# A change to a kernel

A Trainium2 kernel in raw Bass. Each change is traced through the code before it is run; then its result is given, and at the end why.

## The inputs

From the reference program:

~~~python
kernel_name = 'mk_gnn_resnorm_d4_gnn_r16_a76f2f'
~~~

The reference program's inputs, by name, type and shape:

~~~text
x: float32 [6250, 256]
src: int32 [100000]
dst: int32 [100000]
edge_attr_128: float32 [100000, 128]
edge_weight: float32 [100000]
L0_gnn_W: float32 [256, 256]
L0_gnn_b: float32 [256]
L1_gnn_W1: float32 [256, 256]
L1_gnn_b1: float32 [256]
L1_gnn_W2: float32 [256, 256]
L1_gnn_b2: float32 [256]
L1_gnn_eps: float32 []
L1_gnn_gamma: float32 [256]
L1_gnn_beta: float32 [256]
L2_gnn_eps: float32 [1]
L2_gnn_W1: float32 [256, 256]
L2_gnn_b1: float32 [256]
L2_gnn_g1: float32 [256]
L2_gnn_be1: float32 [256]
L2_gnn_W2: float32 [256, 256]
L2_gnn_b2: float32 [256]
L2_gnn_g2: float32 [256]
L2_gnn_be2: float32 [256]
L3_gnn_w_W: float32 [256, 256]
L3_gnn_w_b: float32 [256]
L3_gnn_ew_W: float32 [128, 256]
L3_gnn_ew_b: float32 [256]
L3_gnn_a_W: float32 [768, 1]
L3_gnn_a_b: float32 [1]
~~~

## The kernel

This version passes the check below. Parts that the changes do not touch are left out, as marked.

~~~python
from contextlib import ExitStack
import concourse.bass as bass
from concourse import mybir
P = 128
ALU = mybir.AluOpType
ACT = mybir.ActivationFunctionType
F32 = mybir.dt.float32
I32 = mybir.dt.int32
BF16 = mybir.dt.bfloat16
F32R = mybir.dt.float32r
U8 = mybir.dt.uint8
AX_X = mybir.AxisListType.X
N_NODES = 6250
N_EDGES = 100000
D = 256
D_EDGE = 128
KC = D // P
T = -(-N_NODES // P)
LAST = N_NODES - (T - 1) * P
NPAD = T * P
COLS = 784
EP = N_EDGES // COLS
TAIL = N_EDGES - EP * COLS
EVEN = EP // 16 * 16
SLOPE = 0.2
LN_EPS = 1e-5
BN_EPS = 1e-5
G = 8
RG = 4
R = G * RG
BIN = 16
FULL = BIN * P
SLOTS = T * BIN
SUMS = SLOTS + T
GROUPS = SLOTS // G
ROUNDS = (T - 1) // 2
PADS = T * FULL - N_EDGES
MOST_SLOTS = (N_EDGES + T * (P - 1)) // P
ITERS = -(-MOST_SLOTS // R)
SLOTS3 = ITERS * R
GROUPS3 = SLOTS3 // G
# ... lines 42 to 47 stand in the diff
NO_EDGE = -100000.0
PAD_STEP = 9
assert PAD_STEP * (5 * P - 1) < N_NODES
UC = 7
CH = SLOTS // UC
CB = T // UC
RS = 3
WS = 2 * D
RINGS = (RS, RS, RG, RG3)
assert PADS >= 0 and CH <= P and CH % BIN == 0 and GROUPS % RG == 2 and 2 * G == BIN and R == 2 * BIN
WB = BIN + 1
# ... lines 59 to 66 left out
AR = 4
MARKED = 31
MARKED_END = 40
# ... lines 70 to 75 left out
BIG = 1e30
FLOOR = -1e20
HW = D + 1
SB = 4
NB = -(-T // SB)
NJ = -(-T // 2)
JOB_LAG = 3
# ... lines 83 to 89 left out
ROW_BINS = [list(range(6, T, 2)), *[[6 + 3 * n for n in range(14)]] * 3]
# ... lines 91 to 100 left out
ROW_SLOTS = [[row_slot(b) for b in bins] for bins in ROW_BINS]
# ... lines 102 to 105 left out
def wait(eng, sem, n):
    if not isinstance(n, int) or n > 0:
        eng.wait_ge(sem, n)
def rounds(eng, n, body, first=True):
# ... lines 110 to 151 left out
def work_of(w):
    b, i = divmod(w, WB)
    return (b, i) if b < T - 1 else (b, i + 1)
def work_slot(w):
    b, i = work_of(w)
    return b * BIN + max(i - 1, 0)
def last_work(s):
    b, i = divmod(s, BIN)
    return b * WB + i + (1 if b < T - 1 else 0)
def work_at(w):
    b, i = work_of(w)
    return b * WB + i
def slots_of(g):
    return work_slot(g * G), work_slot(g * G + G - 1) + 1
def first_fills(g):
    lo, hi = slots_of(g)
    new = lo // G if g == 0 else (slots_of(g - 1)[1] - 1) // G + 1
# ... lines 169 to 174 stand in the diff
    n = g % RINGS[layer]
    before = sum(gathers_in(i, h) for i in range(layer) if n < RINGS[i] for h in range(n, GROUPS, RINGS[i]))
    return before + sum(gathers_in(layer, h) for h in range(n, g + 1, RINGS[layer]))
def ring_place(layer, g):
    return (g + 1) % RS if layer < 2 else g % RG
# ... lines 180 to 182 left out
def last_round(i):
    return isinstance(i, int) and i == SITERS - 1
# ... lines 185 to 197 left out
def each_batch(body, first=0, end=NB):
    for b in range(first, end):
        body(b, b % 2, min(SB, T - b * SB))
def gnn_program(nc, a, out):
    with ExitStack() as ctx:
# ... lines 203 to 207 left out
        def two_names(name, shape):
            with nc.sbuf_tensor(name, shape, F32) as whole:
                pass
            return whole, sb(name + "_parts", shape, F32R)
        X = sb("X", [P, T, D])
        ACC = sb("ACC", [P, T * D])
# ... lines 214 to 216 left out
        tile_src = sb("tile_src", [P, SUMS + 1], I32)
# ... lines 218 to 224 left out
        W = sb("W", [P, 2 * KC, D])
        bc = sb("bc", [P, 3, D])
        ewW = sb("ewW", [P, D])
        xT, xT_parts = two_names("xT", [P, 2, KC, SB * P])
        z1 = sb("z1", [P, SB * D])
        ident = sb("ident", [P, P])
        iota = sb("iota", [P, P])
        ones = sb("ones", [P, P])
        before = sb("before", [P, P])
        bias16 = sb("bias16", [P, 2, D], BF16)
        ones16 = sb("ones16", [P, P], BF16)
# ... lines 236 to 245 left out
        token = sb("token", [P, 1])
        lane_no = sb("lane_no", [P, 1])
        att = sb("att", [P, 5, G])
        corr = sb("corr", [P, 2, G])
        rsum = sb("rsum", [P, 2, G])
# ... lines 251 to 264 left out
        ring_3 = ZT[:, o:].rearrange("p (s w) -> p s w", w=HW)
        o = 0
        logit = ZT[:, o:o + G * P].rearrange("p (s e) -> p s e", e=P)
# ... lines 268 to 270 left out
        sel = xT[:, :, :, :].rearrange("p q k n -> p q (k n)")[:, :, 0:G * P].rearrange("p b (s e) -> p b s e", e=P)
# ... lines 272 to 310 left out
        Xf = X[:, :, :].rearrange("p t d -> p (t d)")
# ... lines 312 to 333 left out
        def row_home(layer, q):
            if layer < 2:
                return wide_parts[:, q * SLOTS3:q * SLOTS3 + WS + 2]
            if layer == 2:
                return ZT[:, q * HW:q * HW + D + 1]
            return (ZT[:, 2 * G * P:2 * G * P + HW], W[:, 0:2, :].rearrange("p k d -> p (k d)")[:, 0:HW])[q]
# ... lines 340 to 342 left out
        LW = 1 + G
        place_row = slot_no
        line_sign = wide[:, 2 * SLOTS3:3 * SLOTS3]
        line_c = flat_dst[:, 0:GROUPS3 * 2 * G].rearrange("p (g l j) -> p g l j", l=2, j=G)
# ... lines 347 to 352 left out
        run_lines, sum_lines = [[lines(2 * LW + G) for q in range(2)] for i in range(2)]
        corr_lines = [lines(2 * LW) for q in range(2)]
        line_diff, line_prev, line_bias = [lines(2 * G).rearrange("p (l j) -> p l j", l=2) for i in range(3)]
        total_weight, ended = lines(T), lines(2)
        assert o <= 3 * SLOTS3 + 2
# ... lines 358 to 363 stand in the diff
            return pair[g % 2][:, G:G + 2 * LW]
        def leaving(pair, g):
            return pair[(g + 1) % 2][:, 0:2 * LW]
        bin_tile = [tile[:, 0:SUMS].rearrange("p (b i) -> p b i", i=BIN + 1) for tile in (tile_src, tile_dst)]
        table_at = [flat_dst[:, 400:400 + SUMS], z1[:, 128:128 + SUMS]]
# ... lines 369 to 376 left out
        ps = ctx.enter_context(nc.psum_tensor("ps", [P, 8, 512], F32))
# ... lines 378 to 385 left out
        def y_pair(j, i):
            bank = 6 if isinstance(j, int) and j >= NJ - 2 else 5
            return ps[:, bank, i * D:(i + 1) * D]
        def slot_sum(j):
# ... lines 390 to 395 stand in the diff
            return psf[:, (4 + 2 * q) * 512:(4 + 2 * q) * 512 + G * P]
        names = """units_known list_in list_psum listed cross_ready chain_psum
          bin_psum bins_ready order_known branch_chain split_chain scat2_ready token2 edge_part split_ready w_ready weighed one_ready
          keys_compared start_psum placed place_psum place_known src_in pool_set bucket_ready marked step_ready rank_step pay_set tables_ready bias_split job_in acc_zeroed
          scaled mask_part run_done prefix_out ew_psum lin_ready consts
# ... lines 401 to 410 left out
        sem = {n: ctx.enter_context(nc.semaphore(n)) for n in names.split()}
# ... lines 412 to 418 left out
        rows_in = [[ctx.enter_context(nc.semaphore(f"rows_in{i}_{q}")) for q in range(2)] for i in range(4)]
# ... lines 420 to 435 left out
        def rows_landed(layer, s):
            at = ROW_SLOTS[layer].index(s)
            return rows_in[layer][at % 2], 16 * P * (at // 2 + 1)
# ... lines 439 to 448 left out
        def tiles(view, b, nt):
# ... lines 450 to 458 left out
        def own_tiles(eng, which, at, most=T - 1):
# ... lines 460 to 479 left out
        def rows_free(eng, layer, at):
            if at >= 2:
                eng.wait_ge(sem["summed"], row_slot_summed(layer, ROW_SLOTS[layer][at - 2]))
# ... lines 483 to 487 left out
            if layer == 2:
                eng.wait_ge(sem["summed"], 2 * SUMS)
# ... lines 490 to 512 left out
            load_row(key[1], a["dst"], sem["keys_in"])
# ... lines 514 to 532 left out
                firsts = bass.AP(a["dst"].tensor, a["dst"].offset, [[COLS, P], [1, 1]])
# ... lines 534 to 709 left out
                    pool.wait_ge(sem["summed"], last * G + G + (last * G + G) // BIN)
# ... lines 711 to 714 left out
                pool.wait_ge(sem["sel_ready"], 3 * GROUPS)
# ... lines 716 to 729 left out
                wait(pool, sem["summed"], layer * SUMS)
# ... lines 731 to 747 left out
                        pool.wait_ge(sem["summed"], layer * SUMS + (last_work(used) + 1 if layer == 3 else used + used // BIN + 2))
# ... lines 749 to 772 left out
        def _(act):
# ... lines 774 to 954 left out
            def weigh(r, k):
                g, q = group_of(r, k), k % 2
                wait(act, sem["one_ready"], g + 1)
                wait(act, sem["summed"], sums_until(2, r, k - 1))
                for j in range(G):
                    nc.scalar.activation(sel[:, q, j, :], other[:, j, :], ACT.Copy,
                                         scale=meta_src[:, bass.ds(g * G + j, 1), 2:3].rearrange("p o f -> p (o f)")).then_inc(sem["weighed"], 1)
                act.wait_ge(sem["weighed"], g * G + G)
                act.sem_inc(sem["scaled"], 1)
                act.sem_inc(sem["sel_ready"], 1)
# ... lines 965 to 989 left out
            def bn_relu_0(b, q, nt):
                rows = tiles(acc3, b, nt).rearrange("p t d -> p (t d)")
                for m in range(KC):
                    n = min(nt, 2) * P
                    part = rows.rearrange("p (g k n) -> p g k n", k=KC, n=n)[:, :, m, :]
                    nc.scalar.activation(zt(b, m, nt * P).rearrange("p (g n) -> p g n", n=n), part, ACT.Relu,
                                         bias=mv[:, m, 6:7], scale=mv[:, m, 5:6]).then_inc(sem["bn_applied"], 1)
            def bn_relu_1(b, q, nt):
                for m in range(KC):
                    part = zt(b, m, nt * P)
                    nc.scalar.activation(part, part, ACT.Relu, bias=mv[:, m, 6:7],
                                         scale=mv[:, m, 5:6]).then_inc(sem["bn_applied"], 1)
# ... lines 1002 to 1011 left out
            def normalize_3(b, q, nt):
                wait(act, ln_ready[3], b + 1)
                act.sem_inc(sem["act_may"], 1)
                for j in range(nt):
                    t = b * SB + j
                    one = slice(t, t + 1) if isinstance(t, int) else bass.ds(t, 1)
# ... lines 1018 to 1026 left out
            def relu_rows(b, q, nt):
                wait(act, sem["y_psum"], b + (YB[3] + 1))
                nc.scalar.activation(tiles(ht, b, nt)[:, :, 0:D], node_rows_psum(nt), ACT.Relu,
                                     scale=1.0 - SLOPE).then_inc(sem["h_relu"], 1)
# ... lines 1031 to 1038 left out
            def mask_logits(g):
                wait(act, sem["ne_ready"], g * G + G)
                wait(act, sem["ev_ready"], g + 1)
                wait(act, sem["t_psum"], g)
                for j in range(G):
                    at = work_slot(g * G + j) - work_slot(g * G)
                    nc.scalar.activation(logit[:, j, :], other[:, j, :], ACT.Identity, scale=-BIG,
                                         bias=ev[:, at:at + 1]).then_inc(sem["mask_part"], 1)
                act.wait_ge(sem["mask_part"], g * G + G)
                act.sem_inc(sem["mask_logit"], 1)
# ... lines 1049 to 1055 stand in the diff
                    nc.scalar.activation(probT[:, j, :], att_bank(q)[:, j * P:(j + 1) * P], ACT.Exp,
                                         bias=bias[:, q, j:j + 1], accum_out=rsum[:, q, j:j + 1]).then_inc(sem["probT_ready"], 1)
            def copy_probs(g, q):
                wait(act, sem["summed"], g * G + (3 * SUMS - G))
                for h in range(2):
                    wait(act, sem["p_psum"], g * 2 + (h + 1))
                    nc.scalar.copy(sel[:, q, h * HALF:(h + 1) * HALF, :].rearrange("p s e -> p (s e)"),
                                   att_bank(q)[:, h * HALF * P:(h + 1) * HALF * P]).then_inc(sem["sel_ready"], 1)
            def scale(j):
# ... lines 1065 to 1070 left out
            root_4 = root_job(4)
            def normalize_out(j):
                act.wait_ge(ln_ready[4], j + 1)
                act.sem_inc(sem["act_may"], 1)
                for i in range(in_job(j)):
                    row = place(X, j, i)
                    ins = nc.scalar.activation(row, row, ACT.Identity, scale=job_norms(4)[:, i, 10:11],
                                               bias=job_norms(4)[:, i, 11:12])
                ins.then_inc(sem["rows_done"], 1)
            def attend_round(i):
                last = isinstance(i, int) and i == ITERS - 1
                inside = not isinstance(i, int) or i >= JOB_LAG
                for k in range(RG):
                    g = i * RG + k
                    if not last or k + 1 < RG:
                        exponentials(g + 1, (k + 1) % 2)
                    if not last or k + 1 < RG:
# ... lines 1088 to 1105 stand in the diff
            root_4(NJ - 2)
            normalize_out(NJ - 2)
            root_4(NJ - 1)
            normalize_out(NJ - 1)
        @block.tensor
        def _(pe):
# ... lines 1112 to 1118 left out
            def order_tiles(n):
# ... lines 1120 to 1123 left out
                nc.tensor.transpose(ps[0:T, 7, 200:200 + P], row_key, ident[:, :]).then_inc(sem["endT_psum"], 1)
# ... lines 1125 to 1147 left out
            def turn_list(n):
                for c in (UC, *range(UC)):
                    pe.wait_ge(fetched[c], 16 * (n + 1))
                    m = T if c == UC else CH
                    bank, at = list_home(n, c)
                    for f in range((4, 2)[n]):
                        mm = nc.tensor.transpose(ps[:, bank, at + f * m:at + (f + 1) * m], unit_rows[n][0:m, c, :, f], ident[0:m, 0:m])
                    mm.then_inc(sem["list_psum"], 1)
            def columns_out(b, q, nt, rhs, w0, batch0):
                wait(pe, sem["z_sbuf"], 2 * batch0 + max(b - 1, 0) * 2)
                for m in range(KC):
                    for k in range(KC):
                        mm = nc.tensor.matmul(ps[:, 4 + 2 * q + m, 0:nt * P], W[:, w0 + k, m * P:(m + 1) * P], rhs(k),
                                              start=(k == 0), stop=(k == KC - 1))
                mm.then_inc(sem["z_psum"], 1)
# ... lines 1163 to 1168 left out
            mm.then_inc(sem["wT_psum"], 1)
            pe.wait_ge(sem["wT_ready"], 1)
            def first_columns(j):
# ... lines 1172 to 1176 left out
                mm.then_inc(sem["xT_psum"], 1)
            def first_rows(j):
# ... lines 1179 to 1184 left out
                mm.then_inc(sem["y_psum"], 1)
# ... lines 1186 to 1188 left out
            mm.then_inc(sem["ew_psum"], 1)
# ... lines 1190 to 1196 left out
            mm.then_inc(sem["ew_psum"], 1)
            counts(0)
            def turn_attr(i, u):
# ... lines 1200 to 1204 left out
                mm.then_inc(sem["attrT_psum"], 1)
            def edge_z(i, u):
# ... lines 1207 to 1209 left out
                for j in range(EC):
                    o = ps[:, 2 + 2 * q + j // 2, (j % 2) * D:(j % 2 + 1) * D]
                    nc.tensor.matmul(o, ones16[:, :], bias16[:, 1, :], start=True, stop=False)
                    mm = nc.tensor.matmul(o, attrT[:, u % 4, j * P:(j + 1) * P], ewW[:, :], start=False, stop=True)
                mm.then_inc(sem["ez_psum"], 1)
# ... lines 1215 to 1242 left out
            def add_parts(o, chosen, parts):
                for i, part in enumerate(parts):
                    mm = nc.tensor.matmul(o, chosen, part, start=(i == 0), stop=(i == len(parts) - 1))
                return mm
            def slot_sums(layer, r, k):
                g, n = group_of(r, k), sums_until(layer, r, k)
                first = 1 if k % 2 == 0 else 0
                wait(pe, *ring_filled(layer, r, k))
                wait(pe, sem["sel_ready"], g + (layer * GROUPS + 1))
                if first:
                    wait(pe, sem["cross_ready"], bin_of(r, k) + (layer * T + 1))
                    wait(pe, sem["added"], n - BIN)
                    add_parts(cross_sum, sel_x_parts[:, :] if layer < 2 else sel_x[:, :], ring_slot(layer, r, k, 0)).then_inc(sem["summed"], 1)
                for j in range(G):
                    if j % 2 == 0:
                        wait(pe, sem["added"], n + j - (G - 2))
                    chosen = (sel_parts if layer < 2 else sel)[:, k % 2, j, :]
                    parts = ring_slot(layer, r, k, j)
                    if g * G + j in ROW_SLOTS[layer]:
# ... lines 1262 to 1283 stand in the diff
            for r in range(-1, ROUNDS):
                sums_round(r)
            pe.wait_ge(sem["added"], SUMS)
            turn_list(1)
            def turn_pair(layer, j):
                wait(pe, sem["job_in"], JB[layer] + j + 1)
                pe.wait_ge(sem["xT_sbuf"], XS[layer] + j)
                for k in range(KC):
                    for i in range(in_job(j)):
                        mm = nc.tensor.transpose(ps[:, 4, k * D + i * P:k * D + (i + 1) * P],
                                                 acc3[:, 2 * j + i, k * P:(k + 1) * P], ident[:, :])
                mm.then_inc(sem["xT_psum"], 1)
            def columns_pair(layer, j):
# ... lines 1297 to 1301 left out
                for m in range(KC):
                    for k in range(KC):
                        mm = nc.tensor.matmul(ps[:, 5, m * D:m * D + n], W[:, k, m * P:(m + 1) * P],
                                              job_xT[layer][:, k * D:k * D + n], start=(k == 0), stop=(k == KC - 1))
                mm.then_inc(sem["z_psum"], 1)
            def rows_pair(j):
# ... lines 1308 to 1310 left out
                for i in range(in_job(j)):
                    o = y_pair(j, i)
                    nc.tensor.matmul(o, ones16[:, :], bias16[:, 0, :], start=True, stop=False)
                    for k in range(KC):
                        mm = nc.tensor.matmul(o, job_z[:, k * D + i * P:k * D + (i + 1) * P], W[:, KC + k, :], start=False,
                                              stop=(k == KC - 1))
                mm.then_inc(sem["y_psum"], 1)
# ... lines 1318 to 1349 left out
            pe.wait_ge(sem["added"], 3 * SUMS)
# ... lines 1351 to 1354 left out
            def turn_back(b, q, nt):
                pe.wait_ge(sem["bn_applied"], (NB + b + 1) * KC)
                wait(pe, sem["back_used"], b - 1)
                for j in range(nt):
                    for k in range(KC):
                        c = (j % 2) * D + k * P
                        src = zt(b, k, nt * P)[:, j * P:(j + 1) * P]
                        mm = nc.tensor.transpose(ps[:, 2 * q + j // 2, c:c + P], src, ident[:, :])
                mm.then_inc(sem["back_psum"], 1)
            def node_columns(b, q, nt):
                pe.wait_ge(sem["rows_done"], b + (ROWS[2] + 1))
                pe.wait_ge(sem["xT_sbuf"], b * 2 + XS[3])
                for k in range(KC):
                    for j in range(nt):
                        mm = nc.tensor.transpose(ps[:, 4 + k, j * P:(j + 1) * P],
                                                 acc3[:, b * SB + j, k * P:(k + 1) * P], ident[:, :])
                mm.then_inc(sem["xT_psum"], 1)
            def node_rows(b, q, nt):
# ... lines 1373 to 1378 left out
                for j in range(nt):
                    nc.tensor.matmul(y[:, j, :], ones16[:, :], bias16[:, 0, :], start=True, stop=False)
                    for k in range(KC):
                        mm = nc.tensor.matmul(y[:, j, :], xT[:, q, k, j * P:(j + 1) * P], W[:, k, :], start=False,
                                              stop=(k == KC - 1))
                mm.then_inc(sem["y_psum"], 1)
# ... lines 1385 to 1390 left out
            nc.tensor.transpose(ps[0:T, 6, 0:P], s1[:, :], ident[:, :]).then_inc(sem["c_psum"], 1)
            pe.wait_ge(sem["c_ready"], 1)
            h = SLOTS3 // 2
            for j in range(2):
# ... lines 1395 to 1406 stand in the diff
                        wait(pe, sem["probT_ready"], g * G + (j + HALF))
                    mm = nc.tensor.transpose(att_bank(q)[:, j * P:(j + 1) * P], probT[:, j, :], ident[:, :])
                    if j % HALF == HALF - 1:
# ... lines 1410 to 1427 stand in the diff
            chain = {"dve_chain": 0, "branch_chain": 0}
            linked = ["dve_chain"]
            def link(ins):
                n = linked[0]
                chain[n] += 1
                ins.then_inc(sem[n], 1)
                dve.wait_ge(sem[n], chain[n])
# ... lines 1435 to 1452 left out
            def tile_counts(n, which):
# ... lines 1454 to 1464 left out
                if n == 0:
                    with dve.Fori(0, MARKED) as b:
                        v.tensor_scalar(mask[:, bass.ds(b, 1), :].rearrange("p o c -> p (o c)"), bucket,
                                        iota[:, bass.ds(b, 1)], None, ALU.is_equal, ALU.add,
                                        accum_out=small[:, which, bass.ds(b, 1)]).then_inc(sem["counted"], 1)
# ... lines 1470 to 1513 left out
            def order_tiles(n):
# ... lines 1515 to 1604 left out
                v.tensor_scalar(table_at[n][:, 25 * BIN:SLOTS], halves[1][0], float(P), None, ALU.mult).then_inc(sem["tables_ready"], 1)
# ... lines 1606 to 1616 left out
            def take_list(n):
# ... lines 1618 to 1622 left out
                for c in range(UC):
                    dve.wait_ge(sem["list_psum"], n * (UC + 1) + c + 2)
                    bank, at = list_home(n, c)
                    found = ps[:, bank, at:at + fields * CH].rearrange("p (f s) -> p f s", f=fields)
# ... lines 1627 to 1635 left out
                    v.tensor_tensor(into[:, slots, 1], found[:, 1, :], table_at[n][:, slots], ALU.subtract).then_inc(sem["listed"], 1)
# ... lines 1637 to 1651 left out
            def line_rows():
                tiles = bin_tile[0]
# ... lines 1654 to 1666 left out
                for i in range(2):
                    link(v.tensor_tensor(giver_reset[:, i, :], line_no, own_line[:, 1 - i, :], ALU.mult))
                whole = (T - 1) * WB
                signs = line_sign[:, 0:whole].rearrange("p (b i) -> p b i", i=WB)
                link(v.tensor_tensor(signs, tiles[:, 0:T - 1, :], tiles[:, 0:T - 1, 1:2].to_broadcast([P, T - 1, WB]), ALU.is_equal))
                giver = own_line[:, 0, 0:T - 1].rearrange("p (b o) -> p b o", o=1).to_broadcast([P, T - 1, WB])
                link(v.tensor_tensor(signs, signs, giver, ALU.not_equal))
                link(v.tensor_scalar(line_sign[:, 0:whole], line_sign[:, 0:whole], 2.0, -1.0, ALU.mult, ALU.add))
                link(v.tensor_scalar(line_sign[:, whole:], own_line[:, 1, T - 1:T].to_broadcast([P, BIN]), 2.0, -1.0, ALU.mult, ALU.add))
# ... lines 1676 to 1681 stand in the diff
                h = GROUPS3 // 2
                for j in range(2):
                    dve.wait_ge(sem["c_psum"], 2 + j)
                    sign = line_sign[:, j * h * G:(j + 1) * h * G].rearrange("p (g j) -> p g j", j=G)
                    own = ps[:, 4 + j, 0:h * G].rearrange("p (g j) -> p g j", j=G)
# ... lines 1687 to 1692 stand in the diff
                for i in range(2):
                    o = i * LW + 1
                    own, giver = [row[:, i, 0:T - 1].rearrange("p (m u) -> p m u", u=G) for row in (own_reset, giver_reset)]
                    v.tensor_copy(wide_bins[:, :, o:o + G * step - step + 1:step], giver)
                    v.tensor_copy(wide_bins[:, :, o + 1:o + 1 + (G - 1) * step - step + 1:step], own[:, :, 0:G - 1])
                    v.tensor_copy(wide_bins[:, :, o + (2 * G - 1) * 2 * LW], own[:, :, G - 1])
                    v.tensor_copy(line_reset[:, GROUPS3 - 2, o:o + 1], own_reset[:, i, T - 1:T])
                    v.memset(line_reset[:, :, i * LW], -BIG)
                v.memset(by_line(entering(run_lines, 0), 0, 1), FLOOR)
# ... lines 1702 to 1753 left out
            def first_low(j):
                n = in_job(j)
                dve.wait_ge(sem["parts_hi"], j + 1)
                v.tensor_tensor(split_rows[:, 0:n, D:WS], ps[:, 6, 0:n * D].rearrange("p (t d) -> p t d", d=D),
                                split_rows[:, 0:n, 0:D], ALU.subtract).then_inc(sem["y_used"], 1)
# ... lines 1759 to 1794 left out
                    wait(dve, sem["summed"], sums_until(layer, r, k - 1))
# ... lines 1796 to 1803 left out
                        wait(dve, sem["summed"], sums_until(2, r, k - 1))
# ... lines 1805 to 1807 left out
            def registers(tiles, at, n):
                _, found = nc.values_load_multi_w_load_instructions(
                    tiles[0:1, bass.ds(at, n)], engines=(mybir.EngineType.DVE,), min_val=0,
                    max_val=(T - 1) * D, skip_runtime_bounds_check_because="a slot's tile is one of T")
                return found
# ... lines 1813 to 1820 left out
                    wait(dve, sem["summed"], n + 1)
                    wait(dve, sem["added"], n)
                    v.tensor_tensor(dst, cross_sum, dst, ALU.add).then_inc(sem["added"], 1)
# ... lines 1824 to 1826 left out
                        wait(dve, sem["summed"], n + first + slot_done(j, j))
                    wait(dve, sem["added"], n + first + j)
                    v.tensor_tensor(dst, slot_sum(j), dst, ALU.add).then_inc(sem["added"], 1)
# ... lines 1830 to 1848 left out
                dve.wait_ge(sem["added"], (layer + 1) * SUMS)
# ... lines 1850 to 1981 left out
            for which, (g, be) in enumerate(((G1, BE1), (G2, BE2))):
# ... lines 1983 to 1998 left out
                v.tensor_tensor(mv[:, :, 6], col[:, be:be + 2], mv[:, :, 7], ALU.subtract).then_inc(sem["bn_scale"], 1)
# ... lines 2000 to 2042 left out
            def edge_values(g):
                for h in first_fills(g):
                    dve.wait_ge(*ring_filled_3(h))
                lo, hi = slots_of(g)
                wait(dve, sem["mask_part"], g * G)
                alone = [s for s in range(lo, hi) if s in ROW_SLOTS[3]]
                turns = sorted({lo, hi, min(hi, lo // R3 * R3 + R3), *alone, *[s + 1 for s in alone]})
                for s0, s1_ in zip(turns, turns[1:]):
                    theirs = ring_3[:, s0 % R3:s0 % R3 + s1_ - s0, D]
                    if s0 in alone:
                        dve.wait_ge(*rows_landed(3, s0))
                        theirs = row_home(3, ROW_SLOTS[3].index(s0) % 2)[:, D:HW]
                    ins = v.tensor_tensor(ev[:, s0 - lo:s1_ - lo], theirs, meta_src[:, s0:s1_, 3], ALU.add)
                ins.then_inc(sem["ev_ready"], 1)
                for j in range(G):
                    b, i = work_of(g * G + j)
# ... lines 2059 to 2065 stand in the diff
                now = by_line(ends_at, 1, LW)
                if s > 0:
                    wait(dve, sem["max_ready"], g * MAX_STEPS + s)
                if s == 0:
                    wait(dve, sem["t_psum"], g + 1)
                    v.tensor_reduce(att[:, 1, :], att_bank(q).rearrange("p (s e) -> p s e", e=P), AX_X,
                                    ALU.max).then_inc(sem["max_ready"], 1)
                elif s == 1:
                    both = att[:, 1:2, :].to_broadcast([P, 2, G])
                    v.scalar_tensor_tensor(by_line(entering(run_lines, g), 1, LW), both, FLOOR, line_c[:, g, :, :], ALU.max,
                                           ALU.add).then_inc(sem["max_ready"], 1)
                elif s == 2:
# ... lines 2078 to 2087 stand in the diff
            def end_bins(g):
                for b in bin_ended(g):
                    w = last_work(b * BIN + BIN - 1)
# ... lines 2091 to 2131 stand in the diff
                    max_val=T - 1, skip_runtime_bounds_check_because="a tile ends in one of T bins")
                wait(dve, sem["acc_scaled"], j)
                for i, e in enumerate(found):
                    ins = v.tensor_copy(small[:, 2, i:i + 1], total_weight[:, bass.ds(e, 1)])
                link(ins)
                n = in_job(j)
                link(v.tensor_scalar(small[:, 0, 0:n], small[:, 2, 0:n], 1e-30, None, ALU.max))
                v.reciprocal(small[:, 1, 0:n], small[:, 0, 0:n]).then_inc(sem["scale_ready"], 1)
            def rows_3(j):
                dve.wait_ge(sem["acc_scaled"], j + 1)
# ... lines 2142 to 2147 stand in the diff
            def attend_round(i):
                last = isinstance(i, int) and i == ITERS - 1
                inside = not isinstance(i, int) or i >= JOB_LAG
# ... lines 2151 to 2179 stand in the diff
          "L2_gnn_b1", "L2_gnn_g1", "L2_gnn_be1", "L2_gnn_W2", "L2_gnn_b2", "L2_gnn_g2", "L2_gnn_be2",
          "L3_gnn_w_W", "L3_gnn_w_b", "L3_gnn_ew_W", "L3_gnn_ew_b", "L3_gnn_a_W", "L3_gnn_a_b"]
def kernel(**inputs):
    import numpy as np
# ... lines 2184 to 2197 left out
~~~

## The check

Each version is built for the chip and then run in the instruction-level simulator with its race detector on. The run must end, and the outputs must be finite and agree with the reference within bounds. A version can fail by a data race, a semaphore race, a deadlock, NaN or inf, wrong values, a read of memory that it has not written, or a refusal by the build. The simulator fills memory that was never written with NaN and refuses most reads of bytes that still belong to an earlier tile.

## Change 1, to the kernel above

~~~diff
--- before.py
+++ after.py
@@ -42,6 +42,8 @@
 RG3 = 5
 R3 = G * RG3
 HALF = G // 2
+UNIT_BANKS = 4
+TURN_AT = 6
 FRONT = P
 LIST = FRONT + T * FULL + P
 SPARE = P * COLS - N_EDGES
@@ -169,6 +171,26 @@
     return range(new, (hi - 1) // G + 1)
 def bin_ended(g):
     return [b for b in range(T) if last_work(b * BIN + BIN - 1) // G == g]
+def units_of(g):
+    units = []
+    for j in range(G):
+        b, i = work_of(g * G + j)
+        if units and i > 1 and units[-1][2] == b:
+            units[-1][1] = j + 1
+        else:
+            units.append([j, j + 1, b, i == 0])
+    return [tuple(u) for u in units]
+def units_before(g):
+    return sum(len(units_of(h)) for h in range(g))
+def additions(u):
+    n = 0
+    for g in range(GROUPS3):
+        for j0, j1, b, cross in units_of(g):
+            if u <= 0:
+                return n
+            n += 1 if cross else 2
+            u -= 1
+    return n
 def gathers_in(layer, g):
     return sum(s not in ROW_SLOTS[layer] for s in range(g * G, g * G + G))
 def gathers_until(layer, g):
@@ -358,6 +380,9 @@
         own_line, line_met = ends[:, 2, 0:2, :], ends[:, 2, 2, :]
         own_reset, giver_reset = ends[:, 1, 1:3, :], small[:, 3:5, :]
         line_no = small[:, 5, :]
+        bin_lines = ewW[0:1, 0:3 * T].bitcast(I32).rearrange("p (b n) -> p b n", n=3)
+        line_tile = [line_met, line_no]
+        zero16 = token[:, 0:1].bitcast(BF16)
         def by_line(flat, j0, j1):
             return flat.rearrange("p (l j) -> p l j", l=2)[:, :, j0:j1]
         def entering(pair, g):
@@ -390,6 +415,8 @@
             return ps[:, j // 2, (j % 2) * D:(j % 2 + 1) * D]
         def list_home(n, c):
             return (7 if c == UC else c), 0
+        def unit_bank(n):
+            return ps[:, n % UNIT_BANKS, :]
         def slot_done(n, j):
             return n + (2 if j % 2 == 0 and j + 1 < G else 1)
         def att_bank(q):
@@ -1049,7 +1076,7 @@
             def exponentials(g, q):
                 wait(act, sem["bias_ready"], g + 1)
                 wait(act, sem["run_done"], g - 1)
-                wait(act, sem["added"], g * G + (3 * SUMS - G))
+                wait(act, sem["added"], 3 * SUMS + additions(units_before(g - 1)))
                 nc.scalar.activation(by_line(corr_lines[q], 1, LW), line_diff, ACT.Exp).then_inc(sem["corr_ready"], 1)
                 wait(act, sem["p_psum"], g * 2)
                 for j in range(G):
@@ -1088,18 +1115,19 @@
                         copy_probs(g + 1, (k + 1) % 2)
                     if not last or k + 3 < RG:
                         mask_logits(g + 3)
+                    if k == 0 and i > JOB_LAG:
+                        root_4(i - JOB_LAG - 1)
                     if k == 1 and inside:
-                        if not isinstance(i, int) or i > JOB_LAG:
-                            normalize_out(i - JOB_LAG - 1)
                         scale(i - JOB_LAG)
-                    if k == 3 and inside:
-                        root_4(i - JOB_LAG)
+                    if k == 2 and i > JOB_LAG:
+                        normalize_out(i - JOB_LAG - 1)
             mask_logits(0)
             mask_logits(1)
             exponentials(0, 0)
             mask_logits(2)
             copy_probs(0, 0)
             all_rounds_3(act, attend_round)
+            root_4(NJ - 3)
             scale(NJ - 2)
             normalize_out(NJ - 3)
             scale(NJ - 1)
@@ -1262,22 +1290,40 @@
                         pe.wait_ge(*rows_landed(layer, g * G + j))
                         parts = row_operand(layer, ROW_SLOTS[layer].index(g * G + j) % 2)
                     add_parts(slot_sum(j), chosen, parts).then_inc(sem["summed"], 1)
+            def turn_logits(g, q):
+                wait(pe, sem["mask_logit"], g + 1)
+                wait(pe, sem["sel_ready"], g * 2 + (3 * GROUPS - 2))
+                for j in range(G):
+                    mm = nc.tensor.transpose(att_bank(q)[:, j * P:(j + 1) * P], logit[:, j, :], ident[:, :])
+                mm.then_inc(sem["t_psum"], 1)
+            halves_ahead = []
+            def load_halves(g):
+                _, found = nc.values_load_multi_w_load_instructions(
+                    tile_src[0:1, work_at(g * G):work_at(g * G) + G], engines=(mybir.EngineType.PE,), min_val=0, max_val=D,
+                    skip_runtime_bounds_check_because="a line's half of a bank")
+                halves_ahead.append(found)
             def slot_sums_3(g, q):
                 for h in first_fills(g):
                     wait(pe, *ring_filled_3(h))
-                for j in range(G):
-                    if j % HALF == 0:
-                        wait(pe, sem["sel_ready"], g * 2 + (3 * GROUPS + 1 + j // HALF))
-                    n = g * G + (3 * SUMS + j)
-                    if j % 2 == 0:
-                        wait(pe, sem["added"], n - G + min(2, G - j))
-                    s = work_slot(g * G + j)
-                    rows = ring_3[:, s % R3, 0:D]
-                    if s in ROW_SLOTS[3]:
-                        wait(pe, *rows_landed(3, s))
-                        rows = row_home(3, ROW_SLOTS[3].index(s) % 2)[:, 0:D]
-                    nc.tensor.matmul(slot_sum(j), sel[:, q, j, :], rows,
-                                     start=True, stop=True).then_inc(sem["summed"], 1)
+                halves = halves_ahead.pop()
+                for n, (j0, j1, b, cross) in enumerate(units_of(g), units_before(g)):
+                    wait(pe, sem["added"], 3 * SUMS + additions(n - UNIT_BANKS + 1))
+                    if not cross:
+                        nc.tensor.matmul(unit_bank(n), ones16[:, :], zero16[:, 0:1].to_broadcast([P, 2 * D]), start=True, stop=False)
+                    for j in range(j0, j1):
+                        if j == TURN_AT and g + 2 < GROUPS3:
+                            turn_logits(g + 2, q)
+                        if j == TURN_AT and g + 1 < GROUPS3:
+                            load_halves(g + 1)
+                        if j % HALF == 0:
+                            wait(pe, sem["sel_ready"], g * 2 + (3 * GROUPS + 1 + j // HALF))
+                        s = work_slot(g * G + j)
+                        rows = ring_3[:, s % R3, 0:D]
+                        if s in ROW_SLOTS[3]:
+                            wait(pe, *rows_landed(3, s))
+                            rows = row_home(3, ROW_SLOTS[3].index(s) % 2)[:, 0:D]
+                        into = unit_bank(n)[:, 0:D] if cross else unit_bank(n)[:, bass.ds(halves[j], D)]
+                        nc.tensor.matmul(into, sel[:, q, j, :], rows, start=cross, stop=(j == j1 - 1)).then_inc(sem["summed"], 1)
             def sums_round(r):
                 for k in quarters(r):
                     slot_sums(0, r, k)
@@ -1395,12 +1441,6 @@
                 nc.tensor.matmul(ps[:, 4 + j, 0:h], before[0:T, :], place_row[0:T, j * h:(j + 1) * h], start=True,
                                  stop=True).then_inc(sem["c_psum"], 1)
             pe.wait_ge(sem["c_ready"], 4)
-            def turn_logits(g, q):
-                wait(pe, sem["mask_logit"], g + 1)
-                wait(pe, sem["sel_ready"], g * 2 + (3 * GROUPS - 2))
-                for j in range(G):
-                    mm = nc.tensor.transpose(att_bank(q)[:, j * P:(j + 1) * P], logit[:, j, :], ident[:, :])
-                mm.then_inc(sem["t_psum"], 1)
             def turn_probs(g, q):
                 for j in range(G):
                     if j % HALF == 0:
@@ -1410,18 +1450,15 @@
                         mm.then_inc(sem["p_psum"], 1)
             turn_logits(0, 0)
             turn_logits(1, 1)
+            load_halves(0)
             turn_probs(0, 0)
             slot_sums_3(0, 0)
-            turn_logits(2, 0)
             def attend_round(i):
-                last = isinstance(i, int) and i == ITERS - 1
                 for k in range(RG):
                     g = i * RG + k
-                    if not last or k + 1 < RG:
+                    if g + 1 < GROUPS3:
                         turn_probs(g + 1, (k + 1) % 2)
                         slot_sums_3(g + 1, (k + 1) % 2)
-                    if not last or k + 3 < RG:
-                        turn_logits(g + 3, (k + 1) % 2)
             all_rounds_3(pe, attend_round)
         @block.vector
         def _(dve):
@@ -1676,6 +1713,11 @@
                 at_place = cols[0:T, 37:38]
                 link(v.tensor_scalar(place_row[0:T, 0:whole], tile_src[0:T, 0:whole], P / D, at_place, ALU.mult, ALU.is_equal))
                 link(v.tensor_scalar(place_row[0:T, whole:], tile_src[0:T, whole + 1:SUMS], P / D, at_place, ALU.mult, ALU.is_equal))
+                link(v.tensor_copy(line_met, tiles[:, :, 0]))
+                link(v.tensor_copy(line_no, tiles[:, :, 1]))
+                link(v.tensor_tensor(line_no, line_no, line_met, ALU.subtract))
+                away = giver_reset[:, 0, :]
+                link(v.tensor_copy(line_sign[:, SLOTS3 - T:], line_no))
             def line_tables():
                 dve.wait_ge(sem["c_psum"], 1)
                 v.tensor_copy(before[0:T, :], ps[0:T, 6, 0:P]).then_inc(sem["c_ready"], 1)
@@ -1687,6 +1729,9 @@
                     v.scalar_tensor_tensor(line_c[:, j * h:(j + 1) * h, 0, :], sign, -BIG, own, ALU.mult, ALU.min)
                     v.scalar_tensor_tensor(line_c[:, j * h:(j + 1) * h, 1, :], sign, BIG, own, ALU.mult, ALU.min).then_inc(sem["c_ready"], 1)
                 dve.wait_ge(sem["c_ready"], 3)
+                whole = (T - 1) * WB
+                link(v.tensor_scalar(tile_src[:, 0:whole], line_sign[:, 0:whole], D / 2, D / 2, ALU.mult, ALU.add))
+                link(v.tensor_scalar(tile_src[:, whole + 1:SUMS], line_sign[:, whole:], D / 2, D / 2, ALU.mult, ALU.add))
                 link(v.memset(line_reset[:, :, :], 0.0))
                 wide_bins = wide[:, 0:(T - 1) // G * WB * 2 * LW].rearrange("p (m c) -> p m c", c=WB * 2 * LW)
                 step = 2 * (2 * LW) + 1
@@ -2059,7 +2104,7 @@
                     s = work_slot(g * G + j)
                     lane = lane_x[0][:, b:b + 1] if i == 0 else meta_src[:, s, 1:2]
                     v.tensor_scalar(other[:, j, :], iota[:, :], lane, None, ALU.not_equal).then_inc(sem["ne_ready"], 1)
-            MAX_STEPS = 4
+            MAX_STEPS = 5
             def maxima(g, s):
                 q = g % 2
                 ends_at = leaving(run_lines, g)
@@ -2078,10 +2123,16 @@
                     v.tensor_tensor_scan(ends_at, line_reset[:, g, :], entering(run_lines, g), FLOOR, ALU.add,
                                          ALU.max).then_inc(sem["max_ready"], 1)
                 elif s == 3:
+                    for j0, j1, b, cross in units_of(g):
+                        if j1 - j0 > 1:
+                            last = now[:, :, j1 - 1:j1].to_broadcast([P, 2, j1 - j0 - 1])
+                            ins = v.tensor_copy(now[:, :, j0:j1 - 1], last)
+                    ins.then_inc(sem["max_ready"], 1)
+                elif s == 4:
                     v.tensor_tensor(line_bias, line_c[:, g, :, :], now, ALU.subtract)
                     v.tensor_tensor(line_prev, by_line(ends_at, 0, G), by_line(line_reset[:, g, :], 1, LW),
                                     ALU.add).then_inc(sem["max_ready"], 1)
-                elif s == 4:
+                elif s == 5:
                     wait(dve, sem["corr_ready"], g)
                     v.tensor_tensor(bias[:, q, :], line_bias[:, 0, :], line_bias[:, 1, :], ALU.max)
                     v.tensor_tensor(line_diff, line_prev, now, ALU.subtract).then_inc(sem["bias_ready"], 1)
@@ -2091,41 +2142,54 @@
                     dve.wait_ge(sem["run_done"], g + 1)
                     link(v.scalar_tensor_tensor(ended, by_line(leaving(sum_lines, g), w % G + 1, w % G + 2).rearrange("p l o -> p (l o)"),
                                                 1.0, own_line[:, :, b], ALU.mult, ALU.mult, accum_out=total_weight[:, b:b + 1]))
-            def join_corr(g):
-                dve.wait_ge(sem["corr_ready"], g + 1)
-                both = by_line(corr_lines[g % 2], 1, LW)
-                v.tensor_tensor(corr[:, g % 2, :], both[:, 0, :], both[:, 1, :], ALU.mult).then_inc(sem["corr_joined"], 1)
+            bin_tiles = {}
+            def tiles_of(g):
+                for j0, j1, b, cross in units_of(g):
+                    if b not in bin_tiles:
+                        _, found = nc.values_load_multi_w_load_instructions(
+                            bin_lines[0:1, b, :], engines=(mybir.EngineType.DVE,), min_val=0, max_val=(T - 1) * D,
+                            skip_runtime_bounds_check_because="a line's tile is one of T")
+                        bin_tiles[b] = found
             def attend(g):
                 q = g % 2
-                if g == 0:
-                    join_corr(0)
-                into = registers(tile_src, work_at(g * G), G)
-                dve.wait_ge(sem["corr_joined"], g + 1)
-                for j in range(G):
-                    n = 3 * SUMS + g * G + j
-                    dst = Xf[:, bass.ds(into[j], D)]
-                    if j % 2 == 0:
-                        wait(dve, sem["summed"], slot_done(n, j))
-                    wait(dve, sem["added"], n)
-                    v.scalar_tensor_tensor(dst, dst, corr[:, q, j:j + 1], slot_sum(j), ALU.mult,
-                                           ALU.add).then_inc(sem["added"], 1)
-                    if j == 1 and g > 0:
-                        end_bins(g - 1)
-                    if 2 <= j <= MAX_STEPS + 2 and g + 2 < GROUPS3:
-                        maxima(g + 2, j - 2)
-                    if j == 3 and g + 3 < GROUPS3:
-                        edge_values(g + 3)
-                    if j == 5:
-                        dve.wait_ge(sem["probT_ready"], g * G + G)
-                        both = rsum[:, q:q + 1, :].to_broadcast([P, 2, G])
-                        v.scalar_tensor_tensor(by_line(entering(sum_lines, g), 1, LW), line_c[:, g, :, :], -BIG / 2, both,
-                                               ALU.is_gt, ALU.mult).then_inc(sem["sums_ready"], 1)
+                dve.wait_ge(sem["corr_ready"], g + 1)
+                both = by_line(corr_lines[q], 1, LW)
+                if any(cross for j0, j1, b, cross in units_of(g)):
+                    j = [j0 for j0, j1, b, cross in units_of(g) if cross][0]
+                    v.tensor_tensor(corr[:, q, 0:1], both[:, 0, j:j + 1], both[:, 1, j:j + 1], ALU.mult).then_inc(sem["corr_joined"], 1)
+                n = units_before(g)
+                for j0, j1, b, cross in units_of(g):
+                    wait(dve, sem["summed"], 3 * SUMS + g * G + j1)
+                    if cross:
+                        dve.wait_ge(sem["corr_joined"], sum(work_of(w)[1] == 0 for w in range((g + 1) * G)))
+                    for i in range(1 if cross else 2):
+                        at = 3 * SUMS + additions(n) + i
+                        dst = Xf[:, bass.ds(bin_tiles[b][0 if cross else 1 + i], D)]
+                        scale = corr[:, q, 0:1] if cross else both[:, i, j0:j0 + 1]
+                        wait(dve, sem["added"], at)
+                        v.scalar_tensor_tensor(dst, dst, scale, unit_bank(n)[:, i * D:(i + 1) * D], ALU.mult,
+                                               ALU.add).then_inc(sem["added"], 1)
+                    n += 1
+                if g > 0:
+                    end_bins(g - 1)
+                if g + 3 < GROUPS3:
+                    edge_values(g + 3)
+                if g + 2 < GROUPS3:
+                    maxima(g + 2, 0)
                 if g + 1 < GROUPS3:
-                    join_corr(g + 1)
-                dve.wait_ge(sem["sums_ready"], g + 1)
-                wait(dve, sem["run_done"], g)
-                v.tensor_tensor_scan(leaving(sum_lines, g), corr_lines[q], entering(sum_lines, g), 0.0,
-                                     ALU.mult, ALU.add).then_inc(sem["run_done"], 1)
+                    tiles_of(g + 1)
+                dve.wait_ge(sem["probT_ready"], g * G + G)
+                weights = rsum[:, q:q + 1, :].to_broadcast([P, 2, G])
+                v.scalar_tensor_tensor(by_line(entering(sum_lines, g), 1, LW), line_c[:, g, :, :], -BIG / 2, weights,
+                                       ALU.is_gt, ALU.mult).then_inc(sem["sums_ready"], 1)
+                for s in range(1, MAX_STEPS + 1):
+                    if g + 2 < GROUPS3:
+                        maxima(g + 2, s)
+                    if s == 2:
+                        dve.wait_ge(sem["sums_ready"], g + 1)
+                        wait(dve, sem["run_done"], g)
+                        v.tensor_tensor_scan(leaving(sum_lines, g), corr_lines[q], entering(sum_lines, g), 0.0,
+                                             ALU.mult, ALU.add).then_inc(sem["run_done"], 1)
             def weights_of(j):
                 _, found = nc.values_load_multi_w_load_instructions(
                     end_at[0:1, places(j)], engines=(mybir.EngineType.DVE,), min_val=0,
@@ -2142,6 +2206,7 @@
                 rows = pair(Xf, j)
                 link(v.scalar_tensor_tensor(rows, rows, SLOPE, rows, ALU.mult, ALU.max))
                 link(v.tensor_tensor(rows, rows, pair(ACC, j), ALU.add))
+            def stats_3(j):
                 row_stats(4, j, job_norms(4), [place(X, j, i) for i in range(in_job(j))])
             def scales_3(j):
                 one_over(4, j, job_norms(4), in_job(j), j + ROWS[3])
@@ -2151,29 +2216,34 @@
                 for k in range(RG):
                     attend(i * RG + k)
                     if inside and k == 0:
-                        if not isinstance(i, int) or i > JOB_LAG:
-                            scales_3(i - JOB_LAG - 1)
                         weights_of(i - JOB_LAG)
+                    if i > JOB_LAG and k == 1:
+                        scales_3(i - JOB_LAG - 1)
                     if inside and k == 2:
                         rows_3(i - JOB_LAG)
+                    if inside and k == 3:
+                        stats_3(i - JOB_LAG)
             for g in range(2):
                 edge_values(g)
+            tiles_of(0)
             for s in range(MAX_STEPS + 1):
                 maxima(0, s)
             edge_values(2)
             for s in range(MAX_STEPS + 1):
                 maxima(1, s)
             all_rounds_3(dve, attend_round)
-            dve.wait_ge(sem["added"], 3 * SUMS + SLOTS3)
+            dve.wait_ge(sem["added"], 3 * SUMS + additions(units_before(GROUPS3)))
             dve.wait_ge(sem["run_done"], GROUPS3)
             end_bins(GROUPS3 - 1)
             y, z = NJ - 2, NJ - 1
             scales_3(y - 1)
             weights_of(y)
             rows_3(y)
+            stats_3(y)
             weights_of(z)
             scales_3(y)
             rows_3(z)
+            stats_3(z)
             scales_3(z)
 INPUTS = ["x", "src", "dst", "edge_attr_128", "edge_weight", "L0_gnn_W", "L0_gnn_b", "L1_gnn_W1", "L1_gnn_b1",
           "L1_gnn_W2", "L1_gnn_b2", "L1_gnn_eps", "L1_gnn_gamma", "L1_gnn_beta", "L2_gnn_eps", "L2_gnn_W1",
~~~

### Trace

1. Hunks in order.
 - Constants `UNIT_BANKS = 4`, `TURN_AT = 6`.
 - Helpers `units_of`, `units_before`, `additions`.
 - Views: `bin_lines` (int32 view of `ewW`, partition 0, 3*T columns), `line_tile`, `zero16` (bf16 view of `token`).
 - `unit_bank`: PSUM banks 0 to 3.
 - ScalarE: new `added` count in `exponentials`; `root_4` and `normalize_out` moved.
 - TensorE: `turn_logits` moved inside `slot_sums_3`; register load `load_halves` from `tile_src`; accumulation per unit.
 - `line_rows`: writes to `line_met`, `line_no`, `line_sign[:, SLOTS3 - T:]`; name `away`.
 - `line_tables`: rewrites `tile_src` from `line_sign`.
 - VectorE: fifth maxima step, `tiles_of`, new `attend`, `stats_3` split off, new final counts.

2. Constants. T = 49, SLOTS = 784, SUMS = 833. MOST_SLOTS = (100000 + 49*127)//128 = 829, so ITERS = 26, SLOTS3 = 832, GROUPS3 = 104. `whole` = 48*17 = 816.

3. Units. Group 0: w = 0 is (0,0), cross; w = 1 is (0,1) and opens a unit because `i > 1` fails; w = 2..7 join. Result: (0,1,0,True), (1,8,0,False), three additions. Group 2: w = 16 is (0,16), alone; w = 17 is (1,0), cross; w = 18..23 is one unit. Last group: w = 824..831 is bin 48, i = 9..16, one unit, two additions. The counts agree with `for i in range(1 if cross else 2)` on VectorE.

4. Can TensorE reuse a unit bank too early? Unit n waits `3 * SUMS + additions(n - UNIT_BANKS + 1)`. For n = 4 this is additions(1), all additions of unit 0, whose bank is 4 % 4 = 0. VectorE waits `summed` up to `3 * SUMS + g * G + j1`, the end of its unit, and every matmul with a row operand increments once. VectorE reads one bank while TensorE fills another. This closes.

5. Does the zeroing matmul clear another group's bits? The non-cross unit opens with `start=True, stop=False` over all 512 columns of its own bank, then adds halves with `start=False`. The Trainium skill's PSUM page limits the clearing to the bank and quadrants written, and sets bits on every written column, so both halves accumulate. The transposes at j = 6 go to `att_bank`, banks 4 to 7. Whether `token` holds zero is set by lines left out; it is not used for the verdict.

6. `exponentials(g)` rewrites `corr_lines[g % 2]`, last read by `attend(g-2)`. The wait is additions(units_before(g-1)), all units of groups up to g-2, and `run_done` at g-1 covers the scan of g-2. This closes.

7. What is in `tile_src` when `load_halves` reads it? `line_tables` writes `tile_src[:, 0:816]` from `line_sign[:, 0:816]` with `D / 2, D / 2, ALU.mult, ALU.add`. A sign of -1 gives 0 and +1 gives 256, the halves of a 512-column bank. Columns 817..832 take `line_sign[:, 816:832]`, 16 wide both sides. `work_at(831)` = 48*17+16 = 832. The indices close, provided `line_sign` holds signs.

8. Does it? `line_sign` is filled with ±1 by the two `2.0, -1.0` lines, over 0..831. The added `link(v.tensor_copy(line_sign[:, SLOTS3 - T:], line_no))` then writes columns 783..831, the final 49 signs. `line_no` at that point is `tiles[:, :, 1] - tiles[:, :, 0]`, a difference of tile offsets. The tile values are multiples of D (they were used with `P / D` and with `bass.ds(into[j], D)` in columns), so each difference is 0 or a multiple of 256. A difference of 256 becomes 256*128+128 = 32896 in `tile_src`, against `max_val=D`; a zero becomes 128, straddling both halves. These columns belong to w = 783..831, groups 97 to 103. They also enter `line_c` through `sign`. That is a fault late in layer 3, unless a left-out line rewrites the signs.

9. Who writes `bin_lines`? It is a new name. Its occurrences are the definition `ewW[0:1, 0:3 * T].bitcast(I32)...` and the read `bin_lines[0:1, b, :]` in `tiles_of`. Unchanged left-out lines cannot use a name that did not exist. `line_tile = [line_met, line_no]` and `away = giver_reset[:, 0, :]` are named and never used. So the copies into `line_met` and `line_no` are prepared, and nothing stores the cross, own and giver tiles into `bin_lines`.

10. Could the bytes be right under the name `ewW`? `ewW` is F32 and serves as the moving operand of `edge_z`: `nc.tensor.matmul(o, attrT[...], ewW[:, :], ...)`, a float weight matrix. No printed line puts integer tile offsets there, and the unchanged program had no use for a [T, 3] table of cross, own and giver tiles; it read tiles from `tile_src`. Left-out lines may reuse `ewW` as scratch, but a table laid out as this view would have to be new.

11. First use. VectorE calls `tiles_of(0)` before `all_rounds_3`; group 0 has b = 0 only and loads three registers from `ewW[0, 0:3]` as int32. A float weight of about 0.05 is 0x3D4CCCCD, near 1.03e9; a negative one has the sign bit set. `skip_runtime_bounds_check_because` removes the runtime check.

12. `attend(0)`, unit 0 is cross: `dst = Xf[:, bass.ds(bin_tiles[0][0], D)]`. `Xf` has 49*256 = 12544 columns, so an offset near 1e9 is far outside it. It is read and written on every schedule. The waits before it can be met: `summed` at 3*833+1, `corr_joined` at 1, `added` at 3*833. TensorE's `load_halves(0)` uses columns 0..7, still ±1-derived, so it does not fail earlier.

13. `corr_joined`: for g = 0 the count of cross works below 8 is 1; for g = 2, below 24, it is 2 (w = 0, 17). At most one cross lies in eight works since bins are 17 long. This closes.

14. ScalarE and VectorE moves: `root_4(i - JOB_LAG - 1)` at k = 0 follows `stats_3` at k = 3 of the previous round; `normalize_out` at k = 2 follows `scales_3` at k = 1. The tail adds `root_4(NJ - 3)`. Jobs 0..21 run in rounds 3..25 as indices 0..22, with NJ = 25 leaving 23 and 24 to the tail, and NJ - 3 = 22 matches. No missing job.

15. Weighing. The overwritten signs bite only from group 97. The unwritten `bin_lines` bites in the first group of layer 3 on every schedule, with weight bits as addresses. The forecast is an out-of-bounds access to `X` at `attend(0)`. Should the loaded values somehow lie in range, the sums would land in the wrong tiles and the values would be wrong.

Verdict before the run: it reads memory that it has not written, or goes out of bounds (chance of passing: 3 in 100).

### Result

The version failed with a data race.

~~~text
RaceCondition: Single-core race (core 0)
READ(X) without proper synchronization with prior op WRITE(X) which is Activation instruction #3356, but this READ is only synchronized with Activation instructions through #3355.
Prior Instruction I-63312 : ACT Activation out=[dt.float32@X_set:[[12544, 128], [1, 256]]] in=[dt.float32@X_set:[[12544, 128], [1, 256]], 0, dt.float32@small_set+49:[[294, 128], [1, 1]], 0] func=ActivationFunctionType.Copy 
Current Instruction I-120103 : DVE TensorScalarPtr wait:S[added]>=2546 out=[dt.float32@X_set:R[DVE_tmp_119990][[12544, 128], [1, 256]]] in=[dt.float32@X_set:R[DVE_tmp_119990][[12544, 128], [1, 256]], dt.float32@wide_set+1977:[[2498, 128], [1, 1]], dt.float32@ps_set+1536:[[4096, 128], [1, 256]]] op0=AluOpType.mult reverse0=False op1=AluOpType.add reverse1=False apply_transpose=False is_tensor_scalar_addr=False is_scalar_tensor_tensor=True is_tensor_tensor_scan=False negate_second_output=False  update:S[added]++1
~~~

## Trying a fix

Step 9 found it: nothing stores `bin_lines`. Wait 2546 is addition 47, group 14, bin 6, line 0 in bank 3; its stale register evidently names row 0, which `scale(0)` writes in #3356. Both line tiles must be stored, and step 8's stray copy removed.

~~~diff
--- before.py
+++ after.py
@@ -1716,7 +1716,11 @@
                 link(v.tensor_copy(line_met, tiles[:, :, 0]))
                 link(v.tensor_copy(line_no, tiles[:, :, 1]))
+                link(v.tensor_copy(line_met[:, T - 1:T], line_no[:, T - 1:T]))
                 link(v.tensor_tensor(line_no, line_no, line_met, ALU.subtract))
-                away = giver_reset[:, 0, :]
-                link(v.tensor_copy(line_sign[:, SLOTS3 - T:], line_no))
+                line_rows_f = ewW[0:1, 0:3 * T].rearrange("p (b n) -> p b n", n=3)
+                link(v.tensor_copy(bin_lines[:, :, 0], line_met[0:1, :]))
+                for i in range(2):
+                    link(v.tensor_tensor(line_rows_f[:, :, 1 + i], line_no[0:1, :], own_line[0:1, i, :], ALU.mult))
+                    link(v.tensor_tensor(bin_lines[:, :, 1 + i], line_rows_f[:, :, 1 + i], line_met[0:1, :], ALU.add))
             def line_tables():
                 dve.wait_ge(sem["c_psum"], 1)
~~~

Column 0 gets the cross tile; columns 1 and 2 get the slot-1 tile where `own_line` is one, else the cross tile, matching the signs. Bin 48, which has no cross work, gets its own tile on both lines. The signs stay ±1. Risks: left-out code may use `ewW`, `line_met` or `line_no` later, and a bin without a giver may name a finished tile. Passing is somewhat likelier than not. Chance of passing: 62 in 100.

The patched version stopped with an error in the simulator.

~~~text
ValueError: X: access pattern [[12544, 128], [1, 256]] at element offset 12336, with 4-byte elements, spans bytes [49344, 50368) of each partition, counted from the tensor's first byte there, but the tensor's bytes there are [0, 50176). On trn2 a run past the end does not wrap into the next partition: it lands on whatever is allocated after the tensor in the same one. Keep the access inside the tensor, or allocate one tensor that covers the whole range
~~~

### A second try, on top of the first

The first patch fell short; whether the race itself is gone cannot be told, as the message gives no instruction or group. Offset 12336 is 48 * 256 + 48, and a run of 256 there passes column 12544. With multiples of 256 in `tile_src` and ones and zeros in `own_line`, the patch's sums give only multiples of 256. So a word of `bin_lines` was likely not the one stored: left-out lines probably use `ewW` as scratch, as the in-range stale words of the first run also suggest. The repair can supply a place that nobody else writes after the table is stored. Registers read `tile_src` on partition 0 alone, so partition 32 can carry the table, provided `line_tables` puts its halves on partition 0 only.

~~~diff
--- before.py
+++ after.py
@@ -381,5 +381,5 @@
         own_reset, giver_reset = ends[:, 1, 1:3, :], small[:, 3:5, :]
         line_no = small[:, 5, :]
-        bin_lines = ewW[0:1, 0:3 * T].bitcast(I32).rearrange("p (b n) -> p b n", n=3)
+        bin_lines = tile_src[32:33, 0:3 * T].rearrange("p (b n) -> p b n", n=3)
         line_tile = [line_met, line_no]
         zero16 = token[:, 0:1].bitcast(BF16)
@@ -1718,9 +1718,9 @@
                 link(v.tensor_copy(line_met[:, T - 1:T], line_no[:, T - 1:T]))
                 link(v.tensor_tensor(line_no, line_no, line_met, ALU.subtract))
-                line_rows_f = ewW[0:1, 0:3 * T].rearrange("p (b n) -> p b n", n=3)
-                link(v.tensor_copy(bin_lines[:, :, 0], line_met[0:1, :]))
+                away = tile_src[32:33, 3 * T:4 * T].bitcast(F32)
+                link(v.tensor_copy(bin_lines[:, :, 0], line_met[32:33, :]))
                 for i in range(2):
-                    link(v.tensor_tensor(line_rows_f[:, :, 1 + i], line_no[0:1, :], own_line[0:1, i, :], ALU.mult))
-                    link(v.tensor_tensor(bin_lines[:, :, 1 + i], line_rows_f[:, :, 1 + i], line_met[0:1, :], ALU.add))
+                    link(v.tensor_tensor(away, line_no[32:33, :], own_line[32:33, i, :], ALU.mult))
+                    link(v.tensor_tensor(bin_lines[:, :, 1 + i], away, line_met[32:33, :], ALU.add))
             def line_tables():
                 dve.wait_ge(sem["c_psum"], 1)
@@ -1735,6 +1735,6 @@
                 dve.wait_ge(sem["c_ready"], 3)
                 whole = (T - 1) * WB
-                link(v.tensor_scalar(tile_src[:, 0:whole], line_sign[:, 0:whole], D / 2, D / 2, ALU.mult, ALU.add))
-                link(v.tensor_scalar(tile_src[:, whole + 1:SUMS], line_sign[:, whole:], D / 2, D / 2, ALU.mult, ALU.add))
+                link(v.tensor_scalar(tile_src[0:1, 0:whole], line_sign[0:1, 0:whole], D / 2, D / 2, ALU.mult, ALU.add))
+                link(v.tensor_scalar(tile_src[0:1, whole + 1:SUMS], line_sign[0:1, whole:], D / 2, D / 2, ALU.mult, ALU.add))
                 link(v.memset(line_reset[:, :, :], 0.0))
                 wide_bins = wide[:, 0:(T - 1) // G * WB * 2 * LW].rearrange("p (m c) -> p m c", c=WB * 2 * LW)
~~~

The table now lies where no printed line writes after `line_rows`, and its scratch is 49 words beyond it, so no sum is formed in place. `place_row` has read partition 32 before that, and TensorE still finds its halves on partition 0. The risks are that the register load refuses partition 32, that left-out code reads it, or that the odd offset came from the inputs of the sums. That leaves it less likely than not. Chance of passing: 35 in 100.

The patched version passed the check.

The run confirms a table on partition 32, filled before its loads, without the stray sign copy; the patched version was not run on a chip. It cures the fault with no wait on ScalarE, and apart from that copy, the table's place and the partitions that receive the halves, the change stays. Left-out code must fill `ewW` for `edge_z`, but that it overwrote the first patch's table there remains a guess: the second patch also stopped forming sums in place, and neither was run alone. That no left-out line disturbs partition 32 of `tile_src` rests on the run alone. The name `line_tile` is still unused and could go.

## Why change 1 failed

An address table must be written before its load, in bytes that stay its own until the last load; this follows from the code. Before the change, `attend` took each address from `tile_src`, which was already filled, and so the additions stayed off rows that ScalarE was rewriting: only the address kept them apart, since VectorE's first `acc_scaled` wait that covers a job's `scale` stands in that job's `rows_3`; the one in `weights_of(j)` asks only for a count of j. The new `link` calls cure the addressing and not the order.

A chip would be harmed too, because the additions use the same wrong offsets.

The trace in hindsight. Step 9 found the missing write. Steps 11 and 12 then went wrong: "It is read and written on every schedule", "far outside it". They took the words in `ewW` for float weights, although step 10 had allowed that left-out lines may reuse `ewW` as scratch. The unrepaired run reached group 14 with offsets inside X, so that certainty was unfounded. Step 15 repeated the weight bits as addresses and considered in-range values only as wrong sums.

The printed order left room for the other outcome. `scale(i - JOB_LAG)` on ScalarE writes X in place, which the report shows, since its body is left out, and VectorE waits on `acc_scaled` in `rows_3`, after `attend`. A stale offset that falls in those rows races when no wait orders its addition with that `scale`.

Step 14 says "Jobs 0..21" and then "indices 0..22"; rounds 3 to 25 give 23 jobs, 0 to 22.

Step 8's overwritten signs hold by the code, but the race stopped the run before group 97. The patched version lacks the copy into `line_sign[:, SLOTS3 - T:]`.

To carry over. When a change loads addresses from a new view, find the write that fills it, and check that nothing still needs the old bytes when it is filled and that nothing else writes them until the last load. If no write exists, test in-range leftovers against every job on another engine that is kept apart only by which tile is addressed, before forecasting an out-of-bounds access.
